# A change to a kernel

A Trainium2 kernel in raw Bass. Each change is traced through the code before it is run; then its result is given, and at the end why.

## The inputs

From the reference program:

~~~python
kernel_name = 'mk_macaron_d1_jaxref_r8_4bf8b1'
~~~

The reference program's inputs, by name, type and shape:

~~~text
L0_attn_x: float32 [4, 512, 256]
L0_attn_Wq: float32 [256, 256]
L0_attn_bq: float32 [256]
L0_attn_Wk: float32 [256, 256]
L0_attn_bk: float32 [256]
L0_attn_Wv: float32 [256, 256]
L0_attn_bv: float32 [256]
L0_attn_Wo: float32 [256, 256]
L0_attn_bo: float32 [256]
L0_ffn_Wg: float32 [8, 256, 256]
L0_ffn_Wu: float32 [8, 256, 256]
L0_ffn_Wd: float32 [8, 256, 256]
L0_ffn_Wr: float32 [256, 8]
L0_ffn_temperature: float32 [1]
~~~

## The kernel

This version passes the check below. Parts that the changes do not touch are left out, as marked.

~~~python
import concourse.bass as bass
from concourse import mybir
from contextlib import ExitStack
F32 = mybir.dt.float32
F32R = mybir.dt.float32r
BF16 = mybir.dt.bfloat16
I32 = mybir.dt.int32
ALU = mybir.AluOpType
ACT = mybir.ActivationFunctionType
AX = mybir.AxisListType
P = 128
BATCH, T, D = 4, 512, 256
E, F = 8, 256
H = 16
HD = D // H
KT = D // P
FT = F // P
NT = BATCH * T // P
QT = T // P
EPS = 1e-5
GOLD = 0.36787944117144233
LOWER = 0.21231792754821915
UPPER = 0.5
MASKED = -1.0e30
RSQRT_SEED = float(0x5F3759DF)
CB = E * FT
NBLOCK = 2 * BATCH
NCH = NBLOCK * CB
LAG = 2
EARLY = 8
WARM = 16
NG, NA = 2, 4
NHID, NHT = 3, 2
NWB, NWD, NSTAGE, NST = 2, 2, 3, 3
GH = 4
GR = H // GH
HT = T // 2
HM = P // HD
Q_PARTS = (0, 0, 0, 1, 1, 2)
K_PARTS = (0, 1, 2, 0, 1, 0)
KROWS = len(Q_PARTS) * HD
SROWS = KROWS + 2
LAYOUT = [[(0, 0, 0)], [(1, 0, 0)], [(0, 1, 0), (0, 3, 384)], [(1, 1, 0), (1, 3, 384)],
          [(0, 2, 0), (1, 2, 256)]]
WHERE = {(h, j): (k, c) for k, row in enumerate(LAYOUT) for h, j, c in row}
PB = len(LAYOUT)
GB = 2 * PB
MASKS = 3
CONSTS = 7
ROUTE_PIECES = 8
NEWTON = 3
STATS_OF = [(0, 1), (1, BATCH)] + 2 * [(b, b + 1) for b in range(BATCH)]
def f32(ap):
    return ap.bitcast(F32)
class Chain:
    def __init__(self, eng, sem):
        self.eng, self.sem, self.count = eng, sem, 0
    def __call__(self, ins):
        self.count += 1
        ins.then_inc(self.sem, 1)
        self.eng.wait_ge(self.sem, self.count)
M0, PERIOD = 27.1, 4.55
BY_POOL = {"sg": (1, 2), "sd": (0, 1)}
def schedule():
    at = []
    def put(t, *items):
        at.extend((t, it) for it in items)
    down, high = {}, {}
# ... lines 69 to 84 left out
        sg = (-9.46, -8.8, 0.4, 3.3, 5.2, 7.6, 9.3, 11.0)[e]
        sd = (0.55, 0.9)[e] if e < NWD else down[FT * (e - NWD) + FT - 1] + 0.42
# ... lines 87 to 146 left out
        head = meet[0] - (9.8 if b else 7.65)
# ... lines 148 to 176 left out
            put(meet[GR] + 2.4 + 0.2 * p, ("t2", b, p))
            put(meet[GR] + 3.0 + 0.5 * p, ("wo", b, p))
    assert len({it for _, it in at}) == len(at)
    return spaced({it: t for t, it in at})
def spaced(t):
    follower = {"qk": "ql", "mt": "mx"}
    moved = True
    while moved:
        moved = False
        uses = sorted((it for it in t if it[0] in RING), key=lambda it: t[it])
        for before, it in zip(uses, uses[NA:]):
            left = t[before] + DELAY[LAST[before[0]]][before[0]] + 0.01
            if t[it] < left:
                if it[0] in follower:
                    t[(follower[it[0]],) + it[1:]] += left - t[it]
                t[it] = left
                moved = True
                break
    return [(x, it) for it, x in t.items()]
DELAY = {
    "act": {"wbp": 0.1, "t": 0.19, "hi": 0.34, "xt": 0.12, "x": 0.12, "route": -0.25, "wt": 0.08, "qk": 0.14, "ql": 0.16, "v": 0.45,
            "max": 0.0, "mt": 0.08, "exp": 0.06, "pv": 0.48, "t2": 0.12},
    "dve": {"small": 0.3, "bias": 0.2, "t": 0.32, "h": 0.19, "add": 0.07, "xt": 0.25, "x": 0.25, "z": 0.38, "qk": 0.26, "ql": 0.26, "max": 0.05,
            "mt": 0.2, "t1": 0.12, "t2": 0.24, "wo": 0.4},
    "pool": {"exp": 0.2},
    "sp": {"wt": 0.2, "ql": 0.4, "add": 0.3},
}
def order_of(at, engine):
    late = DELAY.get(engine, {})
    return [it for _, it in sorted(((t + late.get(it[0], 0.0), it) for t, it in at), key=lambda x: x[0])]
LAST = {k: "act" for k in ("wbp", "wt", "v", "exp", "pv")} | {
    k: "dve" for k in ("bias", "xt", "x", "z", "qk", "max", "mt", "t1", "t2", "wo")}
RING = ("bias", "xt", "z", "wbp", "wt", "x", "qk", "v", "max", "mt", "exp", "pv", "t1", "t2", "wo")
def build(nc, A, out):
    with ExitStack() as ctx:
        def sb(name, shape, dt=F32):
            return ctx.enter_context(nc.sbuf_tensor(name, shape, dt))
        def sem(name):
            return ctx.enter_context(nc.semaphore(name))
        def bank(name):
            return ctx.enter_context(nc.psum_tensor(name, [P, 512], F32))
        def dram(name, shape, dt):
            return nc.dram_tensor(name, shape, dt, kind="Internal").ap()
        at = schedule()
        PE_ORDER, ACT_ORDER, DVE_ORDER, POOL_ORDER, SP_ORDER = (
            order_of(at, e) for e in ("pe", "act", "dve", "pool", "sp"))
        USE = {it: k for k, it in enumerate(it for it in PE_ORDER if it[0] in RING)}
        ends = [it[1] for it in POOL_ORDER if it[0] == "newton" and it[2] == 1 and it[1] > 0]
        STATS_DONE = {("ln", q): ends.index(1 if q < BATCH else q - BATCH + 2) + 1 for q in range(1, NBLOCK)}
        STATS_DONE |= {("aln", b): ends.index(BATCH + 2 + b) + 1 for b in range(BATCH)}
        VAR_DONE = {it[1]: k + 1 for k, it in enumerate(it for it in DVE_ORDER if it[0] == "var")}
        XN_BEFORE, latest = {}, {}
        for it in ACT_ORDER:
            if it[0] in ("ln", "aln"):
                if it[2] in latest:
                    XN_BEFORE[it] = latest[it[2]]
                latest[it[2]] = ("xt" if it[0] == "ln" else "x",) + it[1:]
        x_res = sb("x_res", [P, NT, D])
        wgu_hi = sb("wgu_hi", [P, E, KT, 2 * F], F32R)
        wgu_lo = sb("wgu_lo", [P, E, KT, 2 * F], F32R)
# ... lines 237 to 245 left out
        ident = sb("ident", [P, P])
        rev = sb("rev", [P, QT, E])
        mask = sb("mask", [P, T], BF16)
        stats = sb("stats", [P, NT, 6])
        mv = sb("mv", [P, NT, 2])
        var = sb("var", [P, NT])
# ... lines 252 to 254 left out
        xn = [sb(f"xn{i}", [P, 2, D]) for i in range(2)]
# ... lines 256 to 260 left out
        wb = [sb(f"wb{i}", [P, T]) for i in range(NWB)]
        wt = sb("wt", [QT * E, P])
# ... lines 263 to 279 left out
        junk = sb("junk", [P, NA, T], BF16)
        mx = [sb(f"mx{i}", [P, GH * QT]) for i in range(2)]
# ... lines 282 to 291 left out
        rest = sb("rest", [P, HT])
        def over(name, shape, dt, at):
            return nc.alloc_sbuf_tensor_at(name, shape, dt, offset=at)
        ct_hi = [over(f"ct_hi{i}", [P, KT, HT], F32R, x2_at + 2048 * i) for i in range(2)]
# ... lines 296 to 300 left out
        bv_hi = over("bv_hi", [P, KT, P], F32R, cn_at)
        bv_lo = over("bv_lo", [P, KT, P], F32R, cn_at + 1024)
        minus = over("minus", [96, 2 * NST * GH * T // 96], BF16, x2_at)
        gu = [bank(f"gu{i}") for i in range(NG)]
        dn = [bank(f"dn{i}") for i in range(2)]
        ra = [bank(f"ra{i}") for i in range(NA)]
        wts_dram = dram("wts_rows", (NBLOCK, E, QT, P), F32)
        wd_dram = dram("wd_parts", (E, P, FT * 2 * D), F32)
        qk_dram = dram("qk_parts", (BATCH, 2 * KT, 3, P, T), BF16)
# ... lines 310 to 334 left out
        newton = sem("newton")
        xb_done = sem("xb_done")
        wd_st = [sem(f"wd_st{i}") for i in range(NWD)]
        wd_ld = [sem(f"wd_ld{i}") for i in range(NWD)]
        wb_ld = [sem(f"wb_ld{i}") for i in range(NWB)]
        gu_full = sem("gu_full")
        gu_free = sem("gu_free")
        tanh_done = sem("tanh_done")
        hw_done = sem("hw_done")
        hi_done = sem("hi_done")
        lo_done = sem("lo_done")
        down_done = sem("down_done")
        half_done = sem("half_done")
        x_done = sem("x_done")
        ra_full = sem("ra_full")
        ra_free = [sem(f"ra_free{i}") for i in range(NA)]
        st_done = sem("st_done")
        ln_done = sem("ln_done")
        xhi_done = sem("xhi_done")
# ... lines 354 to 372 left out
        def full(it):
            return USE[it] + 1
        def rbank(it):
            return ra[USE[it] % NA]
        def emptied(it):
            return ra_free[USE[it] % NA], USE[it] // NA + 1
        def hidden(n):
            return first_hid[n] if n < NHID else hid[n % NHID]
        def gate_low(e):
            mine = BY_POOL["sg"]
            return (pool_g_lo, mine.index(e) + 1) if e in mine else (g_lo, e + 1 - sum(k < e for k in mine))
        def down_low(e):
            mine = BY_POOL["sd"]
            return (pool_d_lo, mine.index(e) + 1) if e in mine else (d_lo, e + 1 - sum(k < e for k in mine))
        def loads_of(n, ring, first):
            return sum(1 for k in range(first, n + 1) if k % ring == n % ring)
        with nc.Block() as block:
            @block.tensor
            def _(pe):
                mm = nc.tensor.matmul
                def transpose(o, in_):
                    return nc.tensor.transpose(o, in_, ident[:, :])
                pe.wait_ge(consts, 2)
                for it in PE_ORDER:
                    kind = it[0]
                    if kind in RING:
                        o = rbank(it)
                        if USE[it] >= NA:
                            pe.wait_ge(ra_free[USE[it] % NA], USE[it] // NA)
                    if kind in ("g", "u"):
                        n, c = it[1:]
                        q, e, f, s = n // CB, n % CB // FT, n % FT, kind == "u"
                        k = 2 * n + s
                        if c == 0:
                            if n % CB == 0 and not s:
                                pe.wait_ge(*emptied(("xt", q, 0)))
                                pe.wait_ge(*emptied(("xt", q, 1)))
                            if q == 0 and f == 0 and not s:
                                pe.wait_ge(*gate_low(e))
                            if k >= NG:
                                pe.wait_ge(gu_free, k - NG + 1)
                        b_, col = gu[k % NG][:, :], s * F + f * P
                        w_hi, w_lo = wgu_hi[:, e, c, col:col + P], wgu_lo[:, e, c, col:col + P]
                        mm(b_, w_hi, xt_hi[q % 2][:, c, :], start=c == 0, stop=False)
                        mm(b_, w_lo, xt_hi[q % 2][:, c, :], start=False, stop=False)
                        last = mm(b_, w_hi, xt_lo[q % 2][:, c, :], start=False, stop=c == KT - 1)
                        if c == KT - 1:
                            last.then_inc(gu_full, 1)
                    if kind == "d":
                        n, i = it[1:]
# ... lines 423 to 457 left out
                    if kind == "z":
                        q = it[1]
                        pe.wait_ge(r_lo, 1)
                        for i in range(QT):
                            if i % 2 == 0:
                                pe.wait_ge(*emptied(("xt", q, i // 2)))
                            b_, tok = o[:, i * 2 * E:(i + 1) * 2 * E], slice(i * P, (i + 1) * P)
                            for c in range(KT):
                                mm(b_, xt_hi[q % 2][:, c, tok], wr[:, c, :], start=c == 0, stop=False)
                                last = mm(b_, xt_lo[q % 2][:, c, tok], wr[:, c, :], start=False, stop=c == KT - 1)
                        last.then_inc(ra_full, 1)
                    if kind == "warm":
                        pe.wait_ge(x_in[0], 16)
                        for _ in range(WARM):
                            mm(gu[0][:, 0:P], ident[:, :], ident[:, :], start=True, stop=True)
                    if kind == "wbp":
                        pe.wait_ge(wts_done, 1)
                        for i in range(QT):
                            last = mm(o[:, i * P:(i + 1) * P], wts[:, it[1], i:i + 1].to_broadcast([P, P]), ident[:, :],
                                      start=True, stop=True)
                        last.then_inc(ra_full, 1)
                    if kind == "wt":
                        pe.wait_ge(wts_done, it[1] + 1)
# ... lines 481 to 523 left out
                    if kind == "mt":
                        G = it[1] * GR + it[2]
# ... lines 526 to 539 left out
                    if kind == "pv":
                        b, g = it[1:]
                        G = b * GR + g
# ... lines 543 to 565 left out
            def _(act):
# ... lines 567 to 572 left out
                def normalise(dst, t):
                    return nc.scalar.activation(dst, x_res[:, t, :], ACT.Identity, scale=rstd[:, t:t + 1],
                                                bias=shift[:, t:t + 1])
                for it in ACT_ORDER:
                    kind = it[0]
                    if kind in RING:
                        o, freed = rbank(it), ra_free[USE[it] % NA]
                    if kind in ("xt", "wbp", "wt", "x", "qk", "v", "mt", "exp", "pv", "t2"):
                        act.wait_ge(ra_full, full(it))
                    if kind == "small":
# ... lines 583 to 587 left out
                                          minus[48 * c:48 * (c + 1), :]).then_inc(minus_in, 16)
                    if kind == "bias":
                        act.wait_ge(small_in, 64)
                        for c in range(KT):
                            ins = nc.scalar.activation(bv_hi[:, c, :], ident[:, :], ACT.Identity, scale=0.0, bias=bv[:, c:c + 1])
                        ins.then_inc(bv_done, 1)
                    if kind == "sg":
                        e = it[1]
                        act.wait_ge(stage_in[e % NSTAGE], 48 * (e // NSTAGE + 1))
                        nc.scalar.activation(wgu_hi[:, e, :, :], stage[e % NSTAGE][:, :, 0:2 * F],
                                             ACT.Copy).then_inc(g_hi, 1)
# ... lines 599 to 639 left out
                    if kind == "wt":
# ... lines 641 to 644 left out
                        if q == 0:
                            act.wait_ge(*emptied(it))
                            act.dma_start(wts_dram[q].rearrange("e i t -> (e i) t"), wt[:, :]).then_inc(w_st, 16)
                    if kind == "wbp":
                        nc.scalar.activation(wb[it[1]][:, :], o[:, :], ACT.Copy).then_inc(freed, 1)
                    if kind == "t":
                        n = it[1]
                        act.wait_ge(gu_full, 2 * n + 1)
                        if n >= 2 * NHID:
                            act.wait_ge(lo_done, n - NHID + 1)
                        nc.scalar.activation(hidden(n)[:, :], gu[2 * n % NG][:, :], ACT.Tanh,
                                             scale=0.5).then_inc(tanh_done, 1)
                    if kind == "hi":
                        n = it[1]
                        if n >= NHT:
                            act.wait_ge(down_done, n - NHT + 1)
                        if n < NCH - 1:
                            act.wait_ge(hw_done, n + 1)
                            nc.scalar.activation(ht_hi[n % NHT][:, :], hidden(n)[:, :], ACT.Copy).then_inc(hi_done, 1)
                        else:
                            for m in range(2):
# ... lines 666 to 694 left out
                    if kind == "mt":
                        G = it[1] * GR + it[2]
# ... lines 697 to 699 left out
                    if kind == "mx":
                        G = it[1] * GR + it[2]
# ... lines 702 to 726 left out
            def _(dve):
                link = Chain(dve, own)
                a3 = (slice(None),) * 3
                def wide(ap):
                    return ap.unsqueeze(2).to_broadcast([P, QT, E])
                def best(vals):
                    link(nc.vector.tensor_reduce(out=top[:, :], in_=vals, axis=AX.X, op=ALU.max))
                    link(nc.vector.tensor_tensor(eq[a3], vals, wide(top[:, :]), ALU.is_equal))
                    link(nc.vector.tensor_tensor(eq[a3], eq[a3], rev[a3], ALU.mult))
                    link(nc.vector.tensor_reduce(out=top[:, :], in_=eq[a3], axis=AX.X, op=ALU.max))
                def route_piece(q, k):
# ... lines 738 to 767 left out
                    if k == 7:
                        link(nc.vector.tensor_scalar(sums[:, 3, :], sums[:, 3, :], 1e-8, None, ALU.max))
                        link(nc.vector.reciprocal(sums[:, 3, :], sums[:, 3, :]))
                        if q > 0:
                            dve.wait_ge(ra_full, full(("wt", q - 1)))
                        nc.vector.scalar_tensor_tensor(out=wts[:, :, :].rearrange("p e i -> p i e"), in0=zone[a3],
                                                       scalar=0.25, in1=wide(sums[:, 3, :]), op0=ALU.mult,
                                                       op1=ALU.mult).then_inc(wts_done, 1)
                for it in DVE_ORDER:
                    kind = it[0]
                    if kind in RING:
                        o, freed = rbank(it), ra_free[USE[it] % NA]
                    if kind == "small":
                        dve.wait_ge(r_hi, 1)
                        nc.vector.tensor_tensor(wr[:, :, E:2 * E], stage_r[:, :, :], f32(wr[:, :, 0:E]),
                                                ALU.subtract).then_inc(r_lo, 1)
                        dve.wait_ge(consts, 3)
                        link(nc.vector.reciprocal(half_rt[:, :], temp[:, :]))
                        nc.vector.tensor_scalar(half_rt[:, :], half_rt[:, :], 0.5, None, ALU.mult).then_inc(rt_done, 1)
                    if kind == "bias":
                        dve.wait_ge(bv_done, 1)
# ... lines 789 to 860 left out
                    if kind == "z":
                        dve.wait_ge(ra_full, full(it))
                        nc.vector.tensor_reduce(out=z[a3], in_=o[:, 0:QT * 2 * E].rearrange("p (i s e) -> p i e s", i=QT, s=2),
                                                axis=AX.X, op=ALU.add).then_inc(freed, 1)
                    if kind == "route":
                        route_piece(*it[1:])
                    if kind == "t":
                        n = it[1]
                        tb = hidden(n)[:, :]
                        dve.wait_ge(tanh_done, n + 1)
                        nc.vector.scalar_tensor_tensor(out=tb, in0=tb, scalar=1.0, in1=gu[2 * n % NG][:, :], op0=ALU.add,
                                                       op1=ALU.mult).then_inc(gu_free, 1)
                    if kind == "h":
                        n = it[1]
                        tb, up = hidden(n), gu[(2 * n + 1) % NG]
                        dve.wait_ge(gu_free, 2 * n + 1)
                        if n < NCH - 1:
                            dve.wait_ge(gu_full, 2 * n + 2)
                            nc.vector.tensor_tensor(tb[:, :], tb[:, :], up[:, :], ALU.mult).then_inc(gu_free, 1)
                        else:
                            m = n // FT
                            dve.wait_ge(wb_ld[m % NWB], 16 * (m // NWB))
                            nc.vector.tensor_tensor(tb[:, :], tb[:, :], wb[m % NWB][:, :], ALU.mult).then_inc(last_h, 1)
                            dve.wait_ge(last_h, 1)
                            dve.wait_ge(gu_full, 2 * n + 2)
                            halves = [slice(m * HT, (m + 1) * HT) for m in range(2)]
                            for half in halves:
                                nc.vector.tensor_tensor(tb[:, half], tb[:, half], up[:, half], ALU.mult).then_inc(last_h, 1)
                            for k, half in enumerate(halves):
                                dve.wait_ge(last_hi, k + 1)
# ... lines 891 to 920 left out
                    if kind == "max":
                        b, g, s = it[1:]
                        w = (s % QT + 1) * P
                        if b + g + s == 0:
                            dve.wait_ge(consts, 5)
                        dve.wait_ge(ra_full, full(it))
                        nc.vector.tensor_tensor_reduce(out=junk[:, USE[it] % NA, 0:w], in0=o[:, 0:w], in1=mask[:, T - w:T], scale=1.0,
                                                       scalar=-3.0e38, op0=ALU.add, op1=ALU.max,
                                                       accum_out=mx[(b * GR + g) % 2][:, s:s + 1]).then_inc(freed, 1)
                    if kind == "mt":
                        dve.wait_ge(mh_done, it[1] * GR + it[2] + 1)
                        nc.vector.tensor_tensor(mp[:, 1, :], o[0:GH * QT, 0:P], mp[:, 0, :], ALU.subtract).then_inc(freed, 1)
                    if kind == "t1":
                        b, g = it[1:]
# ... lines 935 to 953 left out
            def _(pool):
# ... lines 955 to 966 left out
                def keep_causal(view, n):
                    nc.gpsimd.affine_select(out=view, in_=view, compare_op=ALU.is_ge, fill=0.0, base=0,
                                            pattern=[[0, n], [1, P]], channel_multiplier=-1).then_inc(mk_done, 1)
                link = Chain(pool, newton)
                for it in POOL_ORDER:
# ... lines 972 to 997 left out
                    if kind == "sd" and it[1] in BY_POOL["sd"]:
                        e = it[1]
                        pool.wait_ge(d_hi, e + 1)
                        nc.gpsimd.tensor_tensor(wd[e % NWD][:, :, D:2 * D], stage[e % NSTAGE][:, :, 2 * F:2 * F + D],
                                                f32(wd[e % NWD][:, :, 0:D]), ALU.subtract).then_inc(pool_d_lo, 1)
                    if kind == "hi" and it[1] < NCH - 1:
                        n = it[1]
                        m = n // FT
                        tb = hidden(n)[:, :]
                        pool.wait_ge(gu_free, 2 * n + 2)
                        if m < NWB:
                            pool.wait_ge(*emptied(("wbp", m)))
                        else:
                            pool.wait_ge(wb_ld[m % NWB], 16 * (m // NWB))
                        nc.gpsimd.tensor_tensor(tb, tb, wb[m % NWB][:, :], ALU.mult).then_inc(hw_done, 1)
                    if kind == "lo" and it[1] < NCH - 1:
                        n = it[1]
                        pool.wait_ge(hi_done, n + 1)
                        nc.gpsimd.tensor_tensor(ht_lo[n % NHT][:, :], hidden(n)[:, :], f32(ht_hi[n % NHT][:, :]),
                                                ALU.subtract).then_inc(lo_done, 1)
                    if kind == "exp" and it[3] % PB == PB - 1:
                        pr = it[3] // PB
# ... lines 1020 to 1100 left out
def kernel(**inputs):
# ... lines 1102 to 1104 left out
    def raw(name):
        return np.asarray(inputs["L0_" + name])
    def row(name):
        return np.ascontiguousarray(np.broadcast_to(raw(name)[None, :], (P, raw(name).shape[0])))
# ... lines 1109 to 1125 left out
    A = {n: nc.dram_tensor("in_" + n, a.shape, mybir.dt.from_np(a.dtype), kind="ExternalInput").ap()
         for n, a in arrays.items()}
    out = nc.dram_tensor("out_x", (BATCH * T, D), F32, kind="ExternalOutput").ap()
# ... lines 1129 to 1132 left out
~~~

## The check

Each version is built for the chip and then run in the instruction-level simulator with its race detector on. The run must end, and the outputs must be finite and agree with the reference within bounds. A version can fail by a data race, a semaphore race, a deadlock, NaN or inf, wrong values, a read of memory that it has not written, or a refusal by the build. The simulator fills memory that was never written with NaN and refuses most reads of bytes that still belong to an earlier tile.

## Change 1, to the kernel above

~~~diff
--- before.py
+++ after.py
@@ -29,7 +29,7 @@
 LAG = 2
 EARLY = 8
 WARM = 16
-NG, NA = 2, 4
+NBANK, NA, NG = 6, 4, 3
 NHID, NHT = 3, 2
 NWB, NWD, NSTAGE, NST = 2, 2, 3, 3
 GH = 4
@@ -60,7 +60,7 @@
         ins.then_inc(self.sem, 1)
         self.eng.wait_ge(self.sem, self.count)
 M0, PERIOD = 27.1, 4.55
-BY_POOL = {"sg": (1, 2), "sd": (0, 1)}
+BY_POOL = {"sg": (1, 2), "sd": ()}
 def schedule():
     at = []
     def put(t, *items):
@@ -177,36 +177,284 @@
             put(meet[GR] + 2.4 + 0.2 * p, ("t2", b, p))
             put(meet[GR] + 3.0 + 0.5 * p, ("wo", b, p))
     assert len({it for _, it in at}) == len(at)
-    return spaced({it: t for t, it in at})
-def spaced(t):
-    follower = {"qk": "ql", "mt": "mx"}
-    moved = True
-    while moved:
-        moved = False
-        uses = sorted((it for it in t if it[0] in RING), key=lambda it: t[it])
-        for before, it in zip(uses, uses[NA:]):
-            left = t[before] + DELAY[LAST[before[0]]][before[0]] + 0.01
-            if t[it] < left:
-                if it[0] in follower:
-                    t[(follower[it[0]],) + it[1:]] += left - t[it]
-                t[it] = left
-                moved = True
-                break
-    return [(x, it) for it, x in t.items()]
-DELAY = {
-    "act": {"wbp": 0.1, "t": 0.19, "hi": 0.34, "xt": 0.12, "x": 0.12, "route": -0.25, "wt": 0.08, "qk": 0.14, "ql": 0.16, "v": 0.45,
-            "max": 0.0, "mt": 0.08, "exp": 0.06, "pv": 0.48, "t2": 0.12},
-    "dve": {"small": 0.3, "bias": 0.2, "t": 0.32, "h": 0.19, "add": 0.07, "xt": 0.25, "x": 0.25, "z": 0.38, "qk": 0.26, "ql": 0.26, "max": 0.05,
-            "mt": 0.2, "t1": 0.12, "t2": 0.24, "wo": 0.4},
-    "pool": {"exp": 0.2},
-    "sp": {"wt": 0.2, "ql": 0.4, "add": 0.3},
-}
-def order_of(at, engine):
-    late = DELAY.get(engine, {})
-    return [it for _, it in sorted(((t + late.get(it[0], 0.0), it) for t, it in at), key=lambda x: x[0])]
-LAST = {k: "act" for k in ("wbp", "wt", "v", "exp", "pv")} | {
+    return {it: t for t, it in at}
+RING = ("bias", "xt", "z", "wbp", "wt", "x", "qk", "v", "max", "mt", "exp", "pv", "t1", "t2", "wo")
+FREED_BY = {k: "act" for k in ("wbp", "wt", "v", "exp", "pv")} | {
     k: "dve" for k in ("bias", "xt", "x", "z", "qk", "max", "mt", "t1", "t2", "wo")}
-RING = ("bias", "xt", "z", "wbp", "wt", "x", "qk", "v", "max", "mt", "exp", "pv", "t1", "t2", "wo")
+FIRST = {"dve": {"t": -1.0, "h": -1.0, "max": 0.0, "sg": 0.0, "sd": 0.0, "stats": -0.2, "route": -0.5},
+         "act": {"t": -1.0, "hi": -0.8, "exp": 0.0, "sg": 0.0, "sd": 0.0},
+         "pool": {"exp": -0.3, "newton": -0.6, "xb": 0.0},
+         "pe": {}, "sp": {}}
+BEFORE = {"dve": -0.6, "act": -0.5, "pool": -0.5, "pe": 0.0, "sp": 0.0}
+AFTER_END = {"pe": 0.25, "act": 0.15, "dve": 0.12, "pool": 0.12, "sp": 0.0}
+FREE_ORDER = ("stats", "var", "newton", "ln", "aln", "wb")
+class Plan:
+    def __init__(self, target):
+        self.target, self.ops, self.next = target, {}, {}
+    def add(self, eng, item, length, *needs, port=False, takes=None, frees=None, holds=None, lets=None, kb=0, more=0.0):
+        key = (eng,) + item
+        self.ops[key] = dict(eng=eng, item=item, length=length, needs=[n for n in needs if n], port=port, takes=takes, frees=frees,
+                             holds=holds, lets=lets, kb=kb, more=more,
+                             rank=self.target[item] + FIRST[eng].get(item[0], BEFORE[eng]))
+    def run(self, start):
+        last = {}
+        for key in sorted(self.ops, key=lambda k: (k[0], k[1], k[2:])):
+            o = self.ops[key]
+            if o["item"][0] in FREE_ORDER:
+                continue
+            kind = (key[0], key[1])
+            o["follows"] = last.get(kind)
+            last[kind] = key
+        waits, ready, after = {}, {}, {}
+        for key, o in self.ops.items():
+            pre = [n for n in o["needs"]] + ([o["follows"]] if o.get("follows") else [])
+            for n in pre:
+                assert n in self.ops, (key, n)
+                after.setdefault(n, []).append((key, n in o["needs"]))
+            waits[key], ready[key] = len(pre), 0.0
+        open_ = {e: [k for k in self.ops if k[0] == e and waits[k] == 0] for e in start}
+        free = dict(start)
+        busy_port = {"dve": 0.0, "pool": 0.0}
+        bank_free, bank_turn, in_use = [0.0] * NBANK, [0] * NBANK, {"g": 0, "r": 0}
+        held = {}
+        pipe = 0.0
+        BANK, TURN = {}, {}
+        order = {e: [] for e in start}
+        def earliest(key):
+            o = self.ops[key]
+            e = o["eng"]
+            t = max(free[e], ready[key])
+            if o["port"]:
+                t = max(t, busy_port["pool" if e == "dve" else "dve"])
+            if o["takes"]:
+                side = "g" if o["takes"][0] in "gu" else "r"
+                if in_use[side] >= (NG if side == "g" else NA):
+                    return None
+                spare = [x for x in bank_free if x is not None]
+                if not spare:
+                    return None
+                t = max(t, min(spare))
+            if o["holds"] is not None:
+                if held.get(o["holds"], 0.0) is None:
+                    return None
+                t = max(t, held.get(o["holds"], 0.0))
+            return t
+        left = len(self.ops)
+        while left:
+            best = None
+            for e in start:
+                times = [(earliest(k), k) for k in open_[e]]
+                times = [x for x in times if x[0] is not None]
+                if not times:
+                    continue
+                t0 = min(times)[0]
+                t, key = min((x for x in times if x[0] <= t0 + 0.1), key=lambda x: (self.ops[x[1]]["rank"], x[1]))
+                if best is None or t < best[0]:
+                    best = (t, key)
+            assert best, [(e, open_[e][:4]) for e in start]
+            t, key = best
+            o = self.ops[key]
+            e = o["eng"]
+            open_[e].remove(key)
+            order[e].append(o["item"])
+            left -= 1
+            end = free[e] = t + o["length"]
+            if o["port"]:
+                busy_port[e] = end
+            done = end + AFTER_END[e]
+            if o["kb"]:
+                pipe = max(end + 1.8, pipe) + o["kb"] / 230.0
+                done = pipe
+            done += o["more"]
+            if o["takes"]:
+                side = "g" if o["takes"][0] in "gu" else "r"
+                b = min((x, i) for i, x in enumerate(bank_free) if x is not None)[1]
+                bank_free[b] = None
+                in_use[side] += 1
+                BANK[o["takes"]], TURN[o["takes"]] = b, bank_turn[b]
+                bank_turn[b] += 1
+            if o["frees"]:
+                side = "g" if o["frees"][0] in "gu" else "r"
+                bank_free[BANK[o["frees"]]] = done
+                in_use[side] -= 1
+            if o["holds"] is not None:
+                held[o["holds"]] = None
+            if o["lets"] is not None:
+                held[o["lets"]] = done
+            self.ops[key]["at"] = t
+            for k, timed in after.get(key, ()):
+                waits[k] -= 1
+                if timed:
+                    ready[k] = max(ready[k], done)
+                if waits[k] == 0:
+                    open_[k[0]].append(k)
+        return order, BANK, TURN
+def plan():
+    target = schedule()
+    p = Plan(target)
+    def add(eng, item, *a, **k):
+        if eng == FREED_BY.get(item[0]):
+            k["frees"] = item
+        if eng == "pe" and item[0] in RING:
+            k["takes"] = item
+        p.add(eng, item, *a, **k)
+    last_of = {q: ("pe", "u", CB * (q + 1) - 1, 1) for q in range(NBLOCK)}
+    for b in range(BATCH):
+        add("sp", ("ldx", b), 0.45, kb=512)
+    for e in range(E):
+        low = [("pool" if e in BY_POOL[w] else "dve", w, e) for w in ("sg", "sd")]
+        old = [("pool" if e - NSTAGE in BY_POOL[w] else "dve", w, e - NSTAGE) for w in ("sg", "sd")] if e >= NSTAGE else []
+        add("sp", ("ld", e), 1.5, *old, kb=768)
+        add("act", ("sg", e), 1.0, ("sp", "ld", e))
+        add(low[0][0], ("sg", e), 2.4 if low[0][0] == "pool" else 1.15, ("act", "sg", e), port=True)
+        add("act", ("sd", e), 0.53, ("sp", "ld", e), ("pe", "d", FT * (e - NWD) + FT - 1, QT - 1) if e >= NWD else None,
+            ("sp", "wds", e - NWD) if e >= NWD else None)
+        add(low[1][0], ("sd", e), 1.25 if low[1][0] == "pool" else 0.6, ("act", "sd", e), port=True)
+        add("sp", ("wds", e), 0.45, low[1], kb=512)
+    for k in range(2):
+        old = [("pool" if E + k - NSTAGE in BY_POOL[w] else "dve", w, E + k - NSTAGE) for w in ("sg", "sd")]
+        add("sp", ("la", k), 1.0, *old, kb=512)
+        add("act", ("sa", k), 1.06, ("sp", "la", k))
+        add("dve", ("sa", k), 1.2, ("act", "sa", k), port=True)
+    add("act", ("small",), 1.4)
+    add("dve", ("small",), 0.5, ("act", "small"))
+    add("pe", ("warm",), 0.42 * WARM, ("sp", "ldx", 0))
+    add("act", ("bias",), 0.7, ("pool", "lo", NHID - 1))
+    add("dve", ("bias",), 1.0, ("act", "bias"), ("pe", "bias"))
+    add("pe", ("bias",), 0.71, ("act", "bias"), ("dve", "sa", 1), more=0.8)
+    for n in range(NCH):
+        q, m = n // CB, n // FT
+        head = [("dve", "xt", q, 0), ("dve", "xt", q, 1)] if n % CB == 0 else []
+        low = [("pool" if m in BY_POOL["sg"] else "dve", "sg", m)] if q == 0 and n % FT == 0 else []
+        add("pe", ("g", n, 0), 0.70, *head, *low, takes=("g", n))
+        p.ops["pe", "g", n, 0]["follows"] = None
+        add("pe", ("g", n, 1), 0.70, ("pe", "g", n, 0))
+        add("pe", ("u", n, 0), 0.70, ("pe", "g", n, 1), takes=("u", n))
+        add("pe", ("u", n, 1), 0.70, ("pe", "u", n, 0))
+        add("act", ("t", n), 0.5, ("pe", "g", n, 1), ("pool", "lo", n - NHID) if n >= 2 * NHID else None)
+        add("dve", ("t", n), 0.6, ("act", "t", n), frees=("g", n))
+        add("dve", ("h", n), 0.6, ("dve", "t", n), ("pe", "u", n, 1), frees=("u", n))
+        add("pool", ("hi", n), 1.25, ("dve", "h", n), ("sp", "wb", m) if m >= NWB else ("act", "wbp", m), port=True)
+        add("act", ("hi", n), 0.53, ("pool", "hi", n), ("pe", "d", n - NHT, QT - 1) if n >= NHT else None)
+        add("pool", ("lo", n), 1.25, ("act", "hi", n), port=True)
+        if n % FT or q == 0 and m < 0:
+            ready = []
+        elif q == 0:
+            ready = [("pool" if m in BY_POOL["sd"] else "dve", "sd", m)]
+        else:
+            ready = [("sp", "wdl", m)]
+        if n % CB == 0 and q > 0:
+            ready.append(("dve", "add", q - 1))
+        for i in range(QT):
+            add("pe", ("d", n, i), 0.355, *([("pool", "lo", n)] + ready if i == 0 else []))
+    for q in range(NBLOCK):
+        add("dve", ("add", q), 1.25, ("pe", "d", CB * (q + 1) - 1, QT - 1))
+        if q >= BATCH:
+            add("sp", ("add", q), 0.9, ("dve", "add", q))
+    for m in range(NWB, NBLOCK * E):
+        store = ("act", "wt", 0) if m < E else ("sp", "wt", m // E)
+        add("sp", ("wb", m), 0.4, store, ("pool", "hi", FT * (m - NWB) + FT - 1), kb=256)
+    for m in range(E, NBLOCK * E):
+        add("sp", ("wdl", m), 0.4, ("sp", "wds", m % E), ("pe", "d", FT * (m - NWD) + FT - 1, QT - 1), kb=512)
+    for k in range(len(STATS_OF)):
+        batches = range(*STATS_OF[k])
+        pieces = [("stats", k, j) for j in range(2 * len(batches))]
+        for j, it in enumerate(pieces):
+            b = batches[j // 2]
+            if k < 2:
+                needs = [("sp", "ldx", b)]
+            elif k < BATCH + 2:
+                needs = [("dve", "wo", b, 0), ("dve", "wo", b, 1)]
+            else:
+                needs = [("dve", "add", b)]
+            add("dve", it, 0.8, *needs, ("dve",) + pieces[j - 1] if j else None)
+        add("dve", ("var", k), 0.4 + 0.3 * len(batches), ("dve",) + pieces[-1])
+        eng = "pool" if k else "dve"
+        add(eng, ("newton", k, 0), 2.3 if k else 1.2, ("dve", "var", k), port=True)
+        add(eng, ("newton", k, 1), 1.7 if k else 0.8, (eng, "newton", k, 0), port=True)
+    for q in range(NBLOCK):
+        k = min(q, 1) if q < BATCH else q - BATCH + 2
+        for m in range(2):
+            mine = "dve" if (q, m) == (0, 1) else "act"
+            add(mine, ("ln", q, m), 0.75 if mine == "dve" else 1.0, ("pool" if k else "dve", "newton", k, 1),
+                (("act" if m else "dve"), "ln", q - 1, m) if q > 1 and m == 0 and False else None, holds=("xn", m))
+            add("pe", ("xt", q, m), 0.45, (mine, "ln", q, m), last_of[q - 2] if q > 1 else None, lets=("xn", m))
+            add("act", ("xt", q, m), 0.5, ("pe", "xt", q, m))
+            add("dve", ("xt", q, m), 0.6, ("act", "xt", q, m))
+        add("pe", ("z", q), 1.8, ("dve", "xt", q, 0), ("dve", "xt", q, 1), ("dve", "small"))
+        add("dve", ("z", q), 0.22, ("pe", "z", q), ("act", "route", q - 1, 0) if q else None)
+        add("act", ("route", q, 0), 0.25, ("dve", "z", q))
+        length = (0.8, 0.9, 0.45, 0.9, 0.75, 0.5, 0.55, 0.65)
+        for k in range(ROUTE_PIECES):
+            needs = [("act", "route", q, 0)] if k == 0 else [("dve", "route", q, k - 1)]
+            if k == 0 and q:
+                needs.append(("dve", "route", q - 1, ROUTE_PIECES - 1))
+            if k == 4:
+                needs.append(("act", "route", q, 1))
+            if k == 7 and q:
+                needs.append(("pe", "wt", q - 1))
+            add("dve", ("route", q, k), length[k], *needs, port=True)
+        add("act", ("route", q, 1), 0.35, ("dve", "route", q, 0))
+        add("pe", ("wt", q), 0.12, ("dve", "route", q, ROUTE_PIECES - 1))
+        add("act", ("wt", q), 0.7 if q == 0 else 0.2, ("pe", "wt", q), ("sp" if q > 1 else "act", "wt", q - 1) if q else None,
+            kb=16 if q == 0 else 0)
+        if q:
+            add("sp", ("wt", q), 0.4, ("act", "wt", q), kb=16)
+    for m in range(NWB):
+        add("pe", ("wbp", m), 0.95, ("dve", "route", 0, ROUTE_PIECES - 1))
+        add("act", ("wbp", m), 0.5, ("pe", "wbp", m))
+    for b in range(BATCH):
+        k = BATCH + 2 + b
+        for m in range(2):
+            add("act", ("aln", b, m), 1.0, ("pool", "newton", k, 1), holds=("xn", m))
+            add("pool", ("xb", b, m), 1.25, ("act", "aln", b, m), ("dve", "bias"), port=True)
+            add("pe", ("x", b, m), 0.45, ("act", "aln", b, m), lets=("xn", m))
+            add("act", ("x", b, m), 0.5, ("pe", "x", b, m), ("pe", "wo", b - 2, 1) if b > 1 else None)
+            add("dve", ("x", b, m), 0.6, ("act", "x", b, m))
+            for u in range(4):
+                k8 = b * 8 + m * 4 + u
+                two = ((k8 - 2) // 8, (k8 - 2) // 4 % 2, (k8 - 2) % 4) if k8 >= 2 else None
+                one = ((k8 - 1) // 8, (k8 - 1) // 4 % 2, (k8 - 1) % 4) if k8 >= 1 else None
+                add("pe", ("qk", b, m, u), 0.71, ("dve", "x", b, m), ("dve", "sa", 1))
+                add("act", ("qk", b, m, u), 0.4, ("pe", "qk", b, m, u), ("sp", "ql") + two if two else None)
+                add("dve", ("qk", b, m, u), 0.45, ("act", "qk", b, m, u), ("dve", "ql") + one if one else None)
+                add("act", ("ql", b, m, u), 0.35, ("dve", "qk", b, m, u))
+                add("dve", ("ql", b, m, u), 0.55, ("act", "ql", b, m, u), port=True)
+                add("sp", ("ql", b, m, u), 0.4, ("dve", "ql", b, m, u), kb=192)
+            add("pe", ("v", b, m), 1.42, ("dve", "x", b, m), ("dve", "sa", 1), ("pe", "qk", b, 1, 3) if m else None)
+            add("act", ("v", b, m), 0.5, ("pe", "v", b, m), ("pe", "pv", b - 1, GR - 1) if b else None)
+        for g in range(GR):
+            G = b * GR + g
+            def ago(k):
+                return ((G - k) // GR, (G - k) % GR)
+            slot = ("pe", "exp") + ago(NST) + (GB - 1,) if G >= NST else None
+            add("sp", ("st", b, g), 5.0, ("sp", "ql", b, 1, 1 if g < 2 else 3), slot, kb=768)
+            width = (0.11, 0.118, 0.175, 0.232)
+            time = (0.31, 0.44, 0.57, 0.70)
+            for k in range(GH * QT):
+                add("pe", ("max", b, g, k), width[k % QT], ("sp", "st", b, g), ("pe", "mt") + ago(2) if G >= 2 else None)
+                add("dve", ("max", b, g, k), time[k % QT], ("pe", "max", b, g, k))
+            add("pe", ("mt", b, g), 0.12, ("dve", "max", b, g, GH * QT - 1))
+            add("act", ("mt", b, g), 0.22, ("pe", "mt", b, g), ("act", "mx") + ago(1) if G else None)
+            add("dve", ("mt", b, g), 0.25, ("act", "mt", b, g))
+            add("act", ("mx", b, g), 1.0, ("dve", "mt", b, g), slot, kb=8)
+            row = (0.232, 0.232, 0.285, 0.285, 0.236)
+            for r in range(GB):
+                add("pe", ("exp", b, g, r), row[r % PB], ("act", "mx", b, g))
+                add("act", ("exp", b, g, r), 0.5, ("pe", "exp", b, g, r), ("pe", "pv") + ago(1) if G else None)
+                if r % PB == PB - 1:
+                    add("pool", ("exp", b, g, r), 1.4, ("act", "exp", b, g, r), port=True)
+            add("pe", ("pv", b, g), 2.42, ("pool", "exp", b, g, GB - 1), ("act", "v", b, 0), ("act", "v", b, 1))
+            add("act", ("pv", b, g), 0.5, ("pe", "pv", b, g), ("pe", "t1") + ago(1) if G else None)
+            add("pe", ("t1", b, g), 0.45, ("act", "pv", b, g), ("pe", "t2", b - 1, 1) if g == 0 and b else None)
+            add("dve", ("t1", b, g), 0.7, ("pe", "t1", b, g))
+        for m in range(2):
+            add("pe", ("t2", b, m), 0.45, ("dve", "t1", b, GR - 1))
+            add("act", ("t2", b, m), 0.5, ("pe", "t2", b, m), ("pe", "v", b + 1, 1) if b + 1 < BATCH else None)
+            add("dve", ("t2", b, m), 0.6, ("act", "t2", b, m))
+            add("pe", ("wo", b, m), 1.42, ("dve", "t2", b, m))
+            add("dve", ("wo", b, m), 0.6, ("pe", "wo", b, m), ("pool", "xb", b, m))
+    return p.run({"pe": 1.6, "act": 4.9, "dve": 0.5, "pool": 4.1, "sp": 0.8})
 def build(nc, A, out):
     with ExitStack() as ctx:
         def sb(name, shape, dt=F32):
@@ -217,19 +465,22 @@
             return ctx.enter_context(nc.psum_tensor(name, [P, 512], F32))
         def dram(name, shape, dt):
             return nc.dram_tensor(name, shape, dt, kind="Internal").ap()
-        at = schedule()
-        PE_ORDER, ACT_ORDER, DVE_ORDER, POOL_ORDER, SP_ORDER = (
-            order_of(at, e) for e in ("pe", "act", "dve", "pool", "sp"))
+        order, BANK, TURN = plan()
+        PE_ORDER, ACT_ORDER, DVE_ORDER, POOL_ORDER, SP_ORDER = (order[e] for e in ("pe", "act", "dve", "pool", "sp"))
         USE = {it: k for k, it in enumerate(it for it in PE_ORDER if it[0] in RING)}
+        MAX_USE = {it: k for k, it in enumerate(it for it in DVE_ORDER if it[0] == "max")}
+        MAX_AT = list(MAX_USE)
         ends = [it[1] for it in POOL_ORDER if it[0] == "newton" and it[2] == 1 and it[1] > 0]
         STATS_DONE = {("ln", q): ends.index(1 if q < BATCH else q - BATCH + 2) + 1 for q in range(1, NBLOCK)}
         STATS_DONE |= {("aln", b): ends.index(BATCH + 2 + b) + 1 for b in range(BATCH)}
         VAR_DONE = {it[1]: k + 1 for k, it in enumerate(it for it in DVE_ORDER if it[0] == "var")}
         XN_BEFORE, latest = {}, {}
         for it in ACT_ORDER:
-            if it[0] in ("ln", "aln"):
+            if it[0] in ("ln", "aln") and it != ("ln", 0, 1):
                 if it[2] in latest:
                     XN_BEFORE[it] = latest[it[2]]
+                elif it[2] == 1:
+                    XN_BEFORE[it] = ("xt", 0, 1)
                 latest[it[2]] = ("xt" if it[0] == "ln" else "x",) + it[1:]
         x_res = sb("x_res", [P, NT, D])
         wgu_hi = sb("wgu_hi", [P, E, KT, 2 * F], F32R)
@@ -301,9 +552,8 @@
         bv_hi = over("bv_hi", [P, KT, P], F32R, cn_at)
         bv_lo = over("bv_lo", [P, KT, P], F32R, cn_at + 1024)
         minus = over("minus", [96, 2 * NST * GH * T // 96], BF16, x2_at)
-        gu = [bank(f"gu{i}") for i in range(NG)]
         dn = [bank(f"dn{i}") for i in range(2)]
-        ra = [bank(f"ra{i}") for i in range(NA)]
+        ra = [bank(f"ra{i}") for i in range(NBANK)]
         wts_dram = dram("wts_rows", (NBLOCK, E, QT, P), F32)
         wd_dram = dram("wd_parts", (E, P, FT * 2 * D), F32)
         qk_dram = dram("qk_parts", (BATCH, 2 * KT, 3, P, T), BF16)
@@ -338,7 +588,6 @@
         wd_ld = [sem(f"wd_ld{i}") for i in range(NWD)]
         wb_ld = [sem(f"wb_ld{i}") for i in range(NWB)]
         gu_full = sem("gu_full")
-        gu_free = sem("gu_free")
         tanh_done = sem("tanh_done")
         hw_done = sem("hw_done")
         hi_done = sem("hi_done")
@@ -347,7 +596,7 @@
         half_done = sem("half_done")
         x_done = sem("x_done")
         ra_full = sem("ra_full")
-        ra_free = [sem(f"ra_free{i}") for i in range(NA)]
+        ra_free = [sem(f"ra_free{i}") for i in range(NBANK)]
         st_done = sem("st_done")
         ln_done = sem("ln_done")
         xhi_done = sem("xhi_done")
@@ -373,9 +622,9 @@
         def full(it):
             return USE[it] + 1
         def rbank(it):
-            return ra[USE[it] % NA]
+            return ra[BANK[it]]
         def emptied(it):
-            return ra_free[USE[it] % NA], USE[it] // NA + 1
+            return ra_free[BANK[it]], TURN[it] + 1
         def hidden(n):
             return first_hid[n] if n < NHID else hid[n % NHID]
         def gate_low(e):
@@ -397,21 +646,21 @@
                     kind = it[0]
                     if kind in RING:
                         o = rbank(it)
-                        if USE[it] >= NA:
-                            pe.wait_ge(ra_free[USE[it] % NA], USE[it] // NA)
+                        if TURN[it] > 0:
+                            pe.wait_ge(ra_free[BANK[it]], TURN[it])
                     if kind in ("g", "u"):
                         n, c = it[1:]
                         q, e, f, s = n // CB, n % CB // FT, n % FT, kind == "u"
-                        k = 2 * n + s
+                        use = (kind, n)
                         if c == 0:
                             if n % CB == 0 and not s:
                                 pe.wait_ge(*emptied(("xt", q, 0)))
                                 pe.wait_ge(*emptied(("xt", q, 1)))
                             if q == 0 and f == 0 and not s:
                                 pe.wait_ge(*gate_low(e))
-                            if k >= NG:
-                                pe.wait_ge(gu_free, k - NG + 1)
-                        b_, col = gu[k % NG][:, :], s * F + f * P
+                            if TURN[use] > 0:
+                                pe.wait_ge(ra_free[BANK[use]], TURN[use])
+                        b_, col = rbank(use)[:, :], s * F + f * P
                         w_hi, w_lo = wgu_hi[:, e, c, col:col + P], wgu_lo[:, e, c, col:col + P]
                         mm(b_, w_hi, xt_hi[q % 2][:, c, :], start=c == 0, stop=False)
                         mm(b_, w_lo, xt_hi[q % 2][:, c, :], start=False, stop=False)
@@ -469,7 +718,7 @@
                     if kind == "warm":
                         pe.wait_ge(x_in[0], 16)
                         for _ in range(WARM):
-                            mm(gu[0][:, 0:P], ident[:, :], ident[:, :], start=True, stop=True)
+                            mm(ra[0][:, 0:P], ident[:, :], ident[:, :], start=True, stop=True)
                     if kind == "wbp":
                         pe.wait_ge(wts_done, 1)
                         for i in range(QT):
@@ -576,7 +825,7 @@
                 for it in ACT_ORDER:
                     kind = it[0]
                     if kind in RING:
-                        o, freed = rbank(it), ra_free[USE[it] % NA]
+                        o, freed = rbank(it), ra_free[BANK[it]]
                     if kind in ("xt", "wbp", "wt", "x", "qk", "v", "mt", "exp", "pv", "t2"):
                         act.wait_ge(ra_full, full(it))
                     if kind == "small":
@@ -588,6 +837,7 @@
                                           minus[48 * c:48 * (c + 1), :]).then_inc(minus_in, 16)
                     if kind == "bias":
                         act.wait_ge(small_in, 64)
+                        act.wait_ge(lo_done, NHID)
                         for c in range(KT):
                             ins = nc.scalar.activation(bv_hi[:, c, :], ident[:, :], ACT.Identity, scale=0.0, bias=bv[:, c:c + 1])
                         ins.then_inc(bv_done, 1)
@@ -652,7 +902,7 @@
                         act.wait_ge(gu_full, 2 * n + 1)
                         if n >= 2 * NHID:
                             act.wait_ge(lo_done, n - NHID + 1)
-                        nc.scalar.activation(hidden(n)[:, :], gu[2 * n % NG][:, :], ACT.Tanh,
+                        nc.scalar.activation(hidden(n)[:, :], rbank(("g", n))[:, :], ACT.Tanh,
                                              scale=0.5).then_inc(tanh_done, 1)
                     if kind == "hi":
                         n = it[1]
@@ -776,7 +1026,7 @@
                 for it in DVE_ORDER:
                     kind = it[0]
                     if kind in RING:
-                        o, freed = rbank(it), ra_free[USE[it] % NA]
+                        o, freed = rbank(it), ra_free[BANK[it]]
                     if kind == "small":
                         dve.wait_ge(r_hi, 1)
                         nc.vector.tensor_tensor(wr[:, :, E:2 * E], stage_r[:, :, :], f32(wr[:, :, 0:E]),
@@ -868,15 +1118,15 @@
                         n = it[1]
                         tb = hidden(n)[:, :]
                         dve.wait_ge(tanh_done, n + 1)
-                        nc.vector.scalar_tensor_tensor(out=tb, in0=tb, scalar=1.0, in1=gu[2 * n % NG][:, :], op0=ALU.add,
-                                                       op1=ALU.mult).then_inc(gu_free, 1)
+                        nc.vector.scalar_tensor_tensor(out=tb, in0=tb, scalar=1.0, in1=rbank(("g", n))[:, :], op0=ALU.add,
+                                                       op1=ALU.mult).then_inc(ra_free[BANK["g", n]], 1)
                     if kind == "h":
                         n = it[1]
-                        tb, up = hidden(n), gu[(2 * n + 1) % NG]
-                        dve.wait_ge(gu_free, 2 * n + 1)
+                        tb, up = hidden(n), rbank(("u", n))
+                        dve.wait_ge(*emptied(("g", n)))
                         if n < NCH - 1:
                             dve.wait_ge(gu_full, 2 * n + 2)
-                            nc.vector.tensor_tensor(tb[:, :], tb[:, :], up[:, :], ALU.mult).then_inc(gu_free, 1)
+                            nc.vector.tensor_tensor(tb[:, :], tb[:, :], up[:, :], ALU.mult).then_inc(ra_free[BANK["u", n]], 1)
                         else:
                             m = n // FT
                             dve.wait_ge(wb_ld[m % NWB], 16 * (m // NWB))
@@ -923,8 +1173,11 @@
                         w = (s % QT + 1) * P
                         if b + g + s == 0:
                             dve.wait_ge(consts, 5)
+                        k = MAX_USE[it]
+                        if k >= NA:
+                            dve.wait_ge(*emptied(MAX_AT[k - NA]))
                         dve.wait_ge(ra_full, full(it))
-                        nc.vector.tensor_tensor_reduce(out=junk[:, USE[it] % NA, 0:w], in0=o[:, 0:w], in1=mask[:, T - w:T], scale=1.0,
+                        nc.vector.tensor_tensor_reduce(out=junk[:, k % NA, 0:w], in0=o[:, 0:w], in1=mask[:, T - w:T], scale=1.0,
                                                        scalar=-3.0e38, op0=ALU.add, op1=ALU.max,
                                                        accum_out=mx[(b * GR + g) % 2][:, s:s + 1]).then_inc(freed, 1)
                     if kind == "mt":
@@ -1004,7 +1257,7 @@
                         n = it[1]
                         m = n // FT
                         tb = hidden(n)[:, :]
-                        pool.wait_ge(gu_free, 2 * n + 2)
+                        pool.wait_ge(*emptied(("u", n)))
                         if m < NWB:
                             pool.wait_ge(*emptied(("wbp", m)))
                         else:
~~~

### Trace

1. The hunks, in order.
- Constants: `NBANK, NA, NG = 6, 4, 3`. `BY_POOL["sd"]` becomes empty.
- `spaced`, `DELAY`, `order_of` and `LAST` go. `Plan` and `plan()` arrive and simulate a greedy issue per engine, returning `order`, `BANK` and `TURN`.
- `build`: the engine orders come from the plan. `MAX_USE` and `MAX_AT` are new, and `XN_BEFORE` skips ("ln", 0, 1).
- The `gu` banks and `gu_free` go. `ra` and `ra_free` have six members, addressed by `BANK` and `TURN`.
- PE: g/u use `rbank((kind, n))` and `warm` writes `ra[0]`.
- ACT: `bias` waits `lo_done` 3, and `t` reads `rbank(("g", n))`.
- DVE: `t` and `h` increment `ra_free[...]`, and `max` waits for the use four earlier.
- Pool: `hi` waits `emptied(("u", n))`.

2. PSUM space. Six `ra` banks and two `dn` banks make 8, of 2 KiB each per partition. The Trainium skill's PSUM page gives 8 banks. Before, 2 + 4 + 2 was also 8. The space closes.

3. `BANK` and `TURN`. Does every reader find a key? `takes=("g", n)` and `takes=("u", n)` give g/u keys, and `k["takes"] = item` gives keys to every RING item. `o["takes"][0] in "gu"` is a substring test; "xt", "z", "wt" and the rest are not substrings of "gu", so the sides are right. Turn 0 needs no wait. Turn k waits `ra_free[b] >= k`, and each use but the last chunk's u frees once: DVE `t` for g, DVE `h` for u, `FREED_BY` for the others.

4. Can ACT and DVE increments of one `ra_free[b]` meet in either order? The filler of turn k waits for k increments before writing, and the reader of turn k increments only after that fill. The increments are thus chained through the bank. The last chunk's branch of `h` shows no release in the printed lines; lines 891 to 920 are left out. Pool `hi` skips that n.

5. `junk` slots. DVE `max` number k uses slot k % 4. For k = 4 it waits `emptied(MAX_AT[0])`, whose increment is the completion of max 0 on the same slot. That closes the write over an older write. The increments of `ra_free[b]` are chained through the bank, as in step 4, so the count names the right use.

6. `sd` all on DVE. `down_low(e)` with `mine = ()` returns `(d_lo, e + 1)`, so e = 0 waits 1 and e = 7 waits 8. The DVE `sd` lines are left out, but the plan puts every `("sd", e)` on "dve" in order of e through `follows`. The count fits.

7. `bias` and the overlay. `act.wait_ge(lo_done, NHID)` is 3, and Pool `lo` for n = 0, 1, 2 raises it. `("act", "bias")` needs `("pool", "lo", 2)` in the plan, so ACT's earlier `hi` items precede it. No cycle appears here.

8. `xn`. DVE writes xn[1] for ("ln", 0, 1). The first ACT user of slot 1 gets `XN_BEFORE[it] = ("xt", 0, 1)`. The consumer lines are left out; the mapping itself names the transpose that read those bytes.

9. `gu_full`. It is still one counter, raised by the last matmul of each g(n) and u(n). Readers use absolute numbers: ACT `t` waits `2 * n + 1`, and DVE `h` waits `2 * n + 2`. These are right only if PE completes g0, u0, g1, u1, ... in that order. Does the new plan guarantee it?

10. Dependencies. `add("pe", ("u", n, 0), ..., ("pe", "g", n, 1))` puts u(n) after g(n). For g(n+1), the needs are only `head` and `low`, both empty for n + 1 = 1 (`n % CB` is 1, `n % FT` is 1). `p.ops["pe", "g", n, 0]["follows"] = None` is overwritten in `run` by `o["follows"] = last.get(kind)`, where kind is `("pe", "g")`. So g(1,0) follows g(0,1) alone. Nothing places g(1,1) after u(0,1). The old code had `schedule()` times for the order, with no PE entry in `DELAY`; its body is partly left out.

11. Could the rank keep the order anyway? A timed need gives `ready = done = end + 0.25` on PE. A `follows` edge that is not also a need, such as g(1,0)'s, is untimed: `after` stores `n in o["needs"]`, which is False for it. Let g(0,1) end at E. Then u(0,0) can start at E + 0.25 and g(1,0) at E. The choice keeps only `x[0] <= t0 + 0.1`, so u(0,0) is outside the window however low its rank. g(1,0) is taken unless another PE item with a lower rank is ready at E.

12. The next step by the same rule. g(1,0) ends at E + 0.70 and u(0,0) is now in the window. It runs to E + 1.40. g(1,1) has been ready since E + 0.95, and u(0,1) is ready at E + 1.65. At E + 1.40 the window ends at E + 1.50, so g(1,1) goes first. PE order becomes g(0,1), g(1,0), u(0,0), g(1,1), u(0,1). Banks do not prevent it: g(0), g(1) and u(0) are three, which is `NG`.

13. Do other PE items fill the gaps? In the middle, say n = 40, four `d` pieces of 0.355 may be ready with a lower rank, and a piece run in the gap makes u(n,0) eligible. At n = 0 and 1 no `d` exists yet, since d(0,0) needs `("pool", "lo", 0)`, which comes after t, h and hi. z(0), xt(1, m) may fill one gap. Their targets lie partly in left-out lines, so the fill is not certain, but both gaps of some pair must stay filled over 128 chunks.

14. The effect of a swap at n = 0. `gu_full` is 1 after g(0,1) and 2 after g(1,1). DVE `h` waits `emptied(("g", 0))`, met by `t` of chunk 0, then `gu_full >= 2`, met by g(1,1). The page on TensorE says matmuls complete in program order, so at that count u(0,1)'s three matmuls may still be adding into bank `BANK["u", 0]`. DVE reads that bank with nothing ordering the two. The PSUM page calls TensorE writing and VectorE reading one bank at once a collision.

15. Correcting step 4's reach: bank release stays chained only if `h` reads a finished bank. After an early `h`, `ra_free` is raised while u(0,1) still writes. That compounds the same fault. It stays a memory race rather than a semaphore race, since all `gu_full` increments come from one in-order engine.

16. Weighing. Banks, `junk`, `sd` and `bias` close. The open place is the `gu_full` count, which depends on a PE order that the plan no longer enforces and that its 0.25 timing tends to break at the first chunks. The forecast is an unordered PE write against a DVE read of a PSUM bank. The remaining doubt is whether unseen targets happen to fill every gap.

Verdict before the run: it fails with a data race (chance of passing: 30 in 100).

### Result

The version failed with a data race.

~~~text
PsumBankConflict: PSUM bank conflict (core 0): DVE READ(ra5) and the earlier PE WRITE(ra5) both use PSUM bank 7, partitions 0-31, and nothing orders them: the earlier instruction is PE instruction #58 and engine DVE is only synchronized with PE instructions through #55.
Prior Instruction I-133 :  PE Matmult out=[dt.float32@ra5_set:[[512, 128], [1, 512]]] in=[dt.float32r@xt_lo0_set+512:[[1024, 128], [1, 512]], dt.float32r@wgu_hi_set+768:[[8192, 128], [1, 128]]] start_tensor_calc=False stop_tensor_calc=True tile_size=(128, 128) tile_position=(0, 0)  update:S[gu_full]++1
Current Instruction I-7724 : DVE TensorTensor wait:S[gu_full]>=2 out=[dt.float32@hid_a_57_set:[[512, 128], [1, 512]]] in=[dt.float32@hid_a_57_set:[[512, 128], [1, 512]], dt.float32@ra5_set:[[512, 128], [1, 512]]] op=AluOpType.mult  update:S[ra_free5]++1
~~~

## Trying a fix

Steps 9 to 14 found this fault: `gu_full>=2` covers PE only through #55, while u(0)'s last matmul #58 is still writing `ra5`. The repair must supply counts taken from the actual `PE_ORDER`, for `t` and both branches of `h`; the plan and its bank choices stay unchanged.

~~~diff
--- before.py
+++ after.py
@@ -471,4 +471,6 @@
         MAX_USE = {it: k for k, it in enumerate(it for it in DVE_ORDER if it[0] == "max")}
         MAX_AT = list(MAX_USE)
+        GU_DONE = {it[:2]: k + 1 for k, it in enumerate(
+            it for it in PE_ORDER if it[0] in ("g", "u") and it[2] == KT - 1)}
         ends = [it[1] for it in POOL_ORDER if it[0] == "newton" and it[2] == 1 and it[1] > 0]
         STATS_DONE = {("ln", q): ends.index(1 if q < BATCH else q - BATCH + 2) + 1 for q in range(1, NBLOCK)}
@@ -900,5 +902,5 @@
                     if kind == "t":
                         n = it[1]
-                        act.wait_ge(gu_full, 2 * n + 1)
+                        act.wait_ge(gu_full, GU_DONE["g", n])
                         if n >= 2 * NHID:
                             act.wait_ge(lo_done, n - NHID + 1)
@@ -1126,5 +1128,5 @@
                         dve.wait_ge(*emptied(("g", n)))
                         if n < NCH - 1:
-                            dve.wait_ge(gu_full, 2 * n + 2)
+                            dve.wait_ge(gu_full, GU_DONE["u", n])
                             nc.vector.tensor_tensor(tb[:, :], tb[:, :], up[:, :], ALU.mult).then_inc(ra_free[BANK["u", n]], 1)
                         else:
@@ -1133,5 +1135,5 @@
                             nc.vector.tensor_tensor(tb[:, :], tb[:, :], wb[m % NWB][:, :], ALU.mult).then_inc(last_h, 1)
                             dve.wait_ge(last_h, 1)
-                            dve.wait_ge(gu_full, 2 * n + 2)
+                            dve.wait_ge(gu_full, GU_DONE["u", n])
                             halves = [slice(m * HT, (m + 1) * HT) for m in range(2)]
                             for half in halves:
~~~

Each reader now waits for the increment of its own bank's last matmul, in whatever order PE issues the groups. PE never waits on `gu_full` in the printed lines, and the planned order already puts each reader after its fill, so no cycle is added. A left-out wait on `gu_full` by absolute number, or another order-bound count hidden behind this race, remains the main risk. A pass is somewhat more likely than not. Chance of passing: 62 in 100.

The patched version failed with a data race.

~~~text
RaceCondition: Single-core race (core 0)
WRITE(xn1) without proper synchronization with prior op READ(xn1) which is PE instruction #1084, but this WRITE is only synchronized with PE instructions through #1074.
Prior Instruction I-1350 :  PE Matmult wait:S[aln_done]>=4 out=[dt.float32@ra3_set:[[512, 128], [1, 128]]] in=[dt.float32@ident_set:[[128, 128], [1, 128]], dt.float32@xn1_set:[[512, 128], [1, 128]]] start_tensor_calc=True stop_tensor_calc=True is_transpose=True tile_size=(128, 128) tile_position=(0, 0) 
Current Instruction I-6299 : ACT Activation wait:S[ra_full]>=23 out=[dt.float32@xn1_set:[[512, 128], [1, 256]]] in=[dt.float32@x_res_set+512:[[4096, 128], [1, 256]], dt.float32@shift_set+2:[[16, 128], [1, 1]], dt.float32@rstd_set+2:[[16, 128], [1, 1]], 0] func=ActivationFunctionType.Identity  update:S[aln_done]++1
~~~

### A second try, on top of the first

The bank conflict is gone, and a fault that it hid now shows. PE #1084 transposes `xn1` after `aln_done>=4`. The current write fills `xn1` from `x_res+512`, token tile 2, which is ("aln", 0, 1), and only then adds its own `aln_done`. One increment per tile is likely, so four means the first two `aln` items in index order, while #1084 is likely ("x", 0, 1). Another `aln` item evidently supplied the count. `FREE_ORDER` lists "aln", so `run` gives those items no `follows`, and ACT may issue another batch's half before ("aln", 0, 1), while PE keeps `x` in order. A repair must restore index order on ACT, because the waits on `aln_done` are left out. "ln" has the same freedom beside `ln_done`, so both leave the list.

~~~diff
--- before.py
+++ after.py
@@ -188,5 +188,5 @@
 BEFORE = {"dve": -0.6, "act": -0.5, "pool": -0.5, "pe": 0.0, "sp": 0.0}
 AFTER_END = {"pe": 0.25, "act": 0.15, "dve": 0.12, "pool": 0.12, "sp": 0.0}
-FREE_ORDER = ("stats", "var", "newton", "ln", "aln", "wb")
+FREE_ORDER = ("stats", "var", "newton", "wb")
 class Plan:
     def __init__(self, target):
~~~

With `follows` in force, ACT raises `aln_done` and `ln_done` in the order in which PE consumes `x` and `xt`, so a count names its own tile. The new edges agree with PE's order and should add no cycle over `xn`. The plan after the first moved item changes, however, so bank choices shift and `assert best` could fire. Further left-out counts, or interleaved `newton` pieces, may hide another fault. Passing is about even. Chance of passing: 52 in 100.

The patched version passed the check.

The runs confirm both steps: the bank conflict went with the `GU_DONE` counts, and the `xn1` race went with the index order. The patched version was not run on a chip. It cures both faults; the planner may no longer reorder `aln` or `ln` halves on ACT. That `ln` needed this is unproven and rests on left-out waits. ("ln", 0, 1) is on DVE, outside ACT's `follows`. The repairs were not the only ones, so "must" in the two tries is too strong: a planner edge from u(n-1) to g(n) could also mend `gu_full`, and counts taken from `ACT_ORDER` at the left-out waits could mend `aln_done`. The counts taken from `ACT_ORDER` were not run.

## Why change 1 failed

A wait for an absolute count is right only if each increment that it does not mean to count is ordered after the increments that it does, or after the wait itself. For `gu_full` the assumed order is in `2 * n + 1` and `2 * n + 2`; before the change, `schedule()`'s times, partly left out, kept PE's order. A chip would be harmed: an incomplete sum can be read, and by the Trainium skill's PSUM page overlapping accesses raise `PSUM_COLLISION` (not run).

The second fault has the same rule. `aln_done` counts tiles without naming them, so ACT has to fill them in the order in which PE's waits assume them. `FREE_ORDER` exempted "aln" from `follows`, and no other edge in the plan orders one batch's `aln` half against another's. PE's waits on `aln_done` are left out, so that #1084 belongs to ("x", 0, 1), and that another `aln` item supplied the count, are inferred from the message. The old ACT order also came from `schedule()`'s times.

The trace in hindsight. The forecast was right. Steps 9 to 14 decided it, and the n = 0 pair of step 14 is the pair that the run named.

Step 4 is false in saying that the reader of turn k increments only after that fill; step 15 corrects it for the early `h`.

Step 13 is false in "both gaps of some pair must stay filled": under step 12's timings, with u ranked first, filling either gap lets u(n,1) go before g(n+1,1), and one is needed for every pair.

The result settles the doubt about fillers: they did not save n = 0. Steps 6, 8 and 13 rested partly on left-out lines, and the ranks come from `schedule()`. The early bank release of step 15 follows from the same fault, and the exact counts of the patched version remove it.

Step 16 names the `gu_full` count as the open place, but there was a second one. Step 8 followed the slots of `xn` and did not ask whether the plan keeps `aln` in the order that `aln_done` assumes.

To carry over. To carry over: when a hand-written order is replaced by a planner, list each semaphore that one engine's compute instructions raise and that is waited on by absolute count, and check that a chain of planner edges, backed by the kernel's waits where it crosses engines, keeps each increment that the count does not mean after those that it does, or after the wait, or take the count from the planned order itself; a typical timing or an earlier rank is no such edge.
